# Attention phase: patch embedding moved one image ahead, V given its own PSUM bank, per-bank score handshakes, and patch loads two images ahead

A Trainium2 kernel in raw Bass, reviewed for correctness before it was run.

## The reference

~~~python
import numpy as np
import jax
import jax.numpy as jnp
def _softmax(x, axis=-1):
    return jax.nn.softmax(x, axis=axis)
def _gelu(x):
    return jax.nn.gelu(x, approximate=True)
def _silu(x):
    return jax.nn.silu(x)
def _sigmoid(x):
    return jax.nn.sigmoid(x)
def _layernorm(x, axis=-1, eps=1e-05):
    m = jnp.mean(x, axis=axis, keepdims=True)
    v = jnp.var(x, axis=axis, keepdims=True)
    return (x - m) / jnp.sqrt(v + eps)
def _scatter_add(tgt, idx, src, axis=0):
    return tgt.at[idx].add(src)
def _segment_sum(src, seg, n):
    return jax.ops.segment_sum(src, seg, n)
kernel_name = 'mk_early_fusion_d1_tok_img768_r4_19c204'
def setup_inputs(seed: int=0):
    np.random.seed(seed)
    _w = jnp.asarray
    def _rec_inputs():
        import jax
        import jax.numpy as jnp
        _rk = jax.random.key(seed)
        x = -0.000222058 + 0.999998 * jax.random.normal(jax.random.fold_in(_rk, 1), (16, 3, 96, 96), jnp.float32)
        txt = 0.00118357 + 0.999382 * jax.random.normal(jax.random.fold_in(_rk, 2), (16, 77, 192), jnp.float32)
        return (x, txt)
    x, txt = _rec_inputs()
    def _L0_tok_setup():
        import jax, jax.numpy as jnp
        import numpy as np
        B, C, H, W = (32, 3, 128, 128)
        PH, PW = (16, 16)
        EMBED = 192
        PATCH_DIM = C * PH * PW
        key = jax.random.key(seed)
        k1, k2, k3 = jax.random.split(key, 3)
        x = jax.random.normal(k1, (B, C, H, W), dtype=jnp.float32)
        proj_w = jax.random.normal(k2, (EMBED, PATCH_DIM), dtype=jnp.float32) * PATCH_DIM ** (-0.5)
        proj_b = jax.random.normal(k3, (EMBED,), dtype=jnp.float32) * 0.01
        return {'x': x, 'proj_w': proj_w, 'proj_b': proj_b}
    _L0_tok_all = _L0_tok_setup()
    _L0_tok_in = {k: v for k, v in _L0_tok_all.items() if k in ('proj_w', 'proj_b')}
    del _L0_tok_all
    def _L0_attn_setup():
        import jax, jax.numpy as jnp
        import numpy as np
        B, N, C = (32, 577, 192)
        H = 12
        D = C // H
        key = jax.random.key(seed)
        ks = jax.random.split(key, 4)
        x = jax.random.normal(ks[0], (B, N, C), dtype=jnp.float32)
        w_qkv = jax.random.normal(ks[1], (C, 3 * C), dtype=jnp.float32) * C ** (-0.5)
        b_qkv = jnp.zeros((3 * C,), dtype=jnp.float32)
        scale = jnp.ones((H,), dtype=jnp.float32) * D ** (-0.5)
        w_proj = jax.random.normal(ks[2], (C, C), dtype=jnp.float32) * C ** (-0.5)
        b_proj = jnp.zeros((C,), dtype=jnp.float32)
        return {'x': x, 'w_qkv': w_qkv, 'b_qkv': b_qkv, 'scale': scale, 'w_proj': w_proj, 'b_proj': b_proj}
    _L0_attn_all = _L0_attn_setup()
    _L0_attn_in = {k: v for k, v in _L0_attn_all.items() if k in ('w_qkv', 'b_qkv', 'scale', 'w_proj', 'b_proj')}
    del _L0_attn_all
    def _L0_ffn_setup():
        import jax, jax.numpy as jnp
        import numpy as np
        E = 16
        D = 192
        K = D // 2
        SI = 2 * D
        B, N = (8, 1024)
        def _moe_mlp(x, gw, uw, dw):
            return jax.nn.silu(x @ gw) * (x @ uw) @ dw
        key = jax.random.key(seed)
        ks = jax.random.split(key, 20)
        s = lambda fan_in: 1.0 / np.sqrt(fan_in)
        inp = {}
        inp['hidden_states'] = jax.random.normal(ks[0], (B, N, D), jnp.float32)
        inp['posembed'] = jax.random.normal(ks[1], (E, D), jnp.float32)
        inp['pos_w'] = jax.random.uniform(ks[2], (D, D), jnp.float32, -s(D), s(D))
        inp['pos_b'] = jax.random.uniform(ks[3], (D,), jnp.float32, -s(D), s(D))
        inp['gate_w'] = jax.random.uniform(ks[4], (D, D), jnp.float32, -s(D), s(D))
        inp['gate_b'] = jax.random.uniform(ks[5], (D,), jnp.float32, -s(D), s(D))
        inp['eg_w'] = jax.random.uniform(ks[6], (E, K, D), jnp.float32, -s(K), s(K))
        inp['eu_w'] = jax.random.uniform(ks[7], (E, K, D), jnp.float32, -s(K), s(K))
        inp['ed_w'] = jax.random.uniform(ks[8], (E, D, D), jnp.float32, -s(D), s(D))
        inp['sg_w'] = jax.random.uniform(ks[9], (D, SI), jnp.float32, -s(D), s(D))
        inp['su_w'] = jax.random.uniform(ks[10], (D, SI), jnp.float32, -s(D), s(D))
        inp['sd_w'] = jax.random.uniform(ks[11], (SI, D), jnp.float32, -s(SI), s(SI))
        inp['ln_g'] = jnp.ones((D,), jnp.float32)
        inp['ln_b'] = jnp.zeros((D,), jnp.float32)
        inp['m1_w'] = jax.random.uniform(ks[12], (D, D), jnp.float32, -s(D), s(D))
        inp['m1_b'] = jax.random.uniform(ks[13], (D,), jnp.float32, -s(D), s(D))
        inp['m2_w'] = jax.random.uniform(ks[14], (D, D), jnp.float32, -s(D), s(D))
        inp['m2_b'] = jax.random.uniform(ks[15], (D,), jnp.float32, -s(D), s(D))
        return inp
    _L0_ffn_all = _L0_ffn_setup()
    _L0_ffn_in = {k: v for k, v in _L0_ffn_all.items() if k in ('posembed', 'pos_w', 'pos_b', 'gate_w', 'gate_b', 'eg_w', 'eu_w', 'ed_w', 'sg_w', 'su_w', 'sd_w', 'ln_g', 'ln_b', 'm1_w', 'm1_b', 'm2_w', 'm2_b')}
    del _L0_ffn_all
    return {'x': x, 'txt': txt, 'L0_tok_proj_w': _L0_tok_in['proj_w'], 'L0_tok_proj_b': _L0_tok_in['proj_b'], 'L0_attn_w_qkv': _L0_attn_in['w_qkv'], 'L0_attn_b_qkv': _L0_attn_in['b_qkv'], 'L0_attn_scale': _L0_attn_in['scale'], 'L0_attn_w_proj': _L0_attn_in['w_proj'], 'L0_attn_b_proj': _L0_attn_in['b_proj'], 'L0_ffn_posembed': _L0_ffn_in['posembed'], 'L0_ffn_pos_w': _L0_ffn_in['pos_w'], 'L0_ffn_pos_b': _L0_ffn_in['pos_b'], 'L0_ffn_gate_w': _L0_ffn_in['gate_w'], 'L0_ffn_gate_b': _L0_ffn_in['gate_b'], 'L0_ffn_eg_w': _L0_ffn_in['eg_w'], 'L0_ffn_eu_w': _L0_ffn_in['eu_w'], 'L0_ffn_ed_w': _L0_ffn_in['ed_w'], 'L0_ffn_sg_w': _L0_ffn_in['sg_w'], 'L0_ffn_su_w': _L0_ffn_in['su_w'], 'L0_ffn_sd_w': _L0_ffn_in['sd_w'], 'L0_ffn_ln_g': _L0_ffn_in['ln_g'], 'L0_ffn_ln_b': _L0_ffn_in['ln_b'], 'L0_ffn_m1_w': _L0_ffn_in['m1_w'], 'L0_ffn_m1_b': _L0_ffn_in['m1_b'], 'L0_ffn_m2_w': _L0_ffn_in['m2_w'], 'L0_ffn_m2_b': _L0_ffn_in['m2_b']}
def reference(x, txt, L0_tok_proj_w, L0_tok_proj_b, L0_attn_w_qkv, L0_attn_b_qkv, L0_attn_scale, L0_attn_w_proj, L0_attn_b_proj, L0_ffn_posembed, L0_ffn_pos_w, L0_ffn_pos_b, L0_ffn_gate_w, L0_ffn_gate_b, L0_ffn_eg_w, L0_ffn_eu_w, L0_ffn_ed_w, L0_ffn_sg_w, L0_ffn_su_w, L0_ffn_sd_w, L0_ffn_ln_g, L0_ffn_ln_b, L0_ffn_m1_w, L0_ffn_m1_b, L0_ffn_m2_w, L0_ffn_m2_b):
    import jax
    import jax.numpy as jnp
    def _L0_tok_ref(x, proj_w, proj_b):
        import jax, jax.numpy as jnp
        import numpy as np
        B, C, H, W = (32, 3, 128, 128)
        PH, PW = (16, 16)
        EMBED = 192
        PATCH_DIM = C * PH * PW
        b, c, h, w = x.shape
        nh, nw = (h // PH, w // PW)
        patches = x.reshape(b, c, nh, PH, nw, PW)
        patches = patches.transpose(0, 2, 4, 1, 3, 5).reshape(b, nh * nw, c * PH * PW)
        out = jnp.einsum('blp,ep->ble', patches, proj_w) + proj_b
        return out
    def _L0_attn_ref(x, w_qkv, b_qkv, scale, w_proj, b_proj):
        import jax, jax.numpy as jnp
        import numpy as np
        B, N, C = (32, 577, 192)
        H = 12
        D = C // H
        b, n, c = x.shape
        h = scale.shape[0]
        d = c // h
        qkv = (x @ w_qkv + b_qkv).reshape(b, n, 3, h, d)
        q = qkv[:, :, 0]
        k = qkv[:, :, 1]
        v = qkv[:, :, 2]
        attn = jnp.einsum('bihd,bjhd->bhij', q, k) * scale[None, :, None, None]
        if n > 1:
            mask = jnp.zeros((n, n), dtype=bool).at[1:, 1:].set(jnp.eye(n - 1, dtype=bool))
            attn = jnp.where(mask[None, None], -jnp.inf, attn)
        attn = jax.nn.softmax(attn, axis=-1)
        out = jnp.einsum('bhij,bjhd->bihd', attn, v).reshape(b, n, c)
        return out @ w_proj + b_proj
    def _L0_ffn_ref(hidden_states, posembed, pos_w, pos_b, gate_w, gate_b, eg_w, eu_w, ed_w, sg_w, su_w, sd_w, ln_g, ln_b, m1_w, m1_b, m2_w, m2_b):
        import jax, jax.numpy as jnp
        import numpy as np
        E = 16
        D = 192
        K = D // 2
        SI = 2 * D
        B, N = (8, 1024)
        def _moe_mlp(x, gw, uw, dw):
            return jax.nn.silu(x @ gw) * (x @ uw) @ dw
        pe = jax.nn.softmax(posembed @ pos_w + pos_b, axis=-1)
        y = _moe_mlp(hidden_states, sg_w, su_w, sd_w)
        for i in range(E):
            gate_feature = hidden_states * pe[i] @ gate_w + gate_b
            gate_weight, gate_idx = jax.lax.top_k(gate_feature, K)
            gate_weight = jax.nn.softmax(gate_weight, axis=-1)
            gathered = jnp.take_along_axis(hidden_states, gate_idx, axis=-1)
            y = y + _moe_mlp(gathered * gate_weight, eg_w[i], eu_w[i], ed_w[i])
        mu = jnp.mean(y, axis=-1, keepdims=True)
        var = jnp.mean(jnp.square(y - mu), axis=-1, keepdims=True)
        yn = (y - mu) * jax.lax.rsqrt(var + 1e-06) * ln_g + ln_b
        return jax.nn.silu(yn @ m1_w + m1_b) @ m2_w + m2_b
    h = _L0_tok_ref(x, L0_tok_proj_w, L0_tok_proj_b)
    h = jnp.concatenate([h, txt], axis=1)
    h = h + _L0_attn_ref(_layernorm(h, axis=-1), L0_attn_w_qkv, L0_attn_b_qkv, L0_attn_scale, L0_attn_w_proj, L0_attn_b_proj)
    h = h + _L0_ffn_ref(_layernorm(h, axis=-1), L0_ffn_posembed, L0_ffn_pos_w, L0_ffn_pos_b, L0_ffn_gate_w, L0_ffn_gate_b, L0_ffn_eg_w, L0_ffn_eu_w, L0_ffn_ed_w, L0_ffn_sg_w, L0_ffn_su_w, L0_ffn_sd_w, L0_ffn_ln_g, L0_ffn_ln_b, L0_ffn_m1_w, L0_ffn_m1_b, L0_ffn_m2_w, L0_ffn_m2_b)
    return h
_drawn_inputs = setup_inputs
def setup_inputs(seed=0):
    import zlib
    import numpy as np
    out = dict(_drawn_inputs(seed))
    spreads = {'L0_attn_b_qkv': (0.0, 0.1),
     'L0_attn_scale': (0.25, 0.2),
     'L0_attn_b_proj': (0.0, 0.1),
     'L0_ffn_ln_g': (1.0, 0.2),
     'L0_ffn_ln_b': (0.0, 0.449)}
    factors = {'L0_tok_proj_b': 8.0,
     'L0_ffn_posembed': 8.0,
     'L0_ffn_pos_w': 8.0,
     'L0_ffn_pos_b': 22.76,
     'L0_ffn_gate_w': 8.0,
     'L0_ffn_gate_b': 8.0,
     'L0_ffn_eg_w': 8.0,
     'L0_ffn_eu_w': 8.0,
     'L0_ffn_ed_w': 8.0,
     'L0_ffn_m1_b': 4.347}
    for name, (base, spread) in spreads.items():
        noise = np.random.default_rng([zlib.crc32(name.encode()), seed]).standard_normal(out[name].shape)
        drawn = base * np.exp(spread * noise) if base else spread * noise
        out[name] = jnp.asarray(drawn.astype(out[name].dtype))
    for name, factor in factors.items():
        out[name] = (out[name] * factor).astype(out[name].dtype)
    return out
~~~

## The kernel before

This version passed the check below.

Parts that the change does not touch are left out, as marked.

~~~python
from contextlib import ExitStack
import concourse.bass as bass
from concourse import mybir
F32 = mybir.dt.float32
BF16 = mybir.dt.bfloat16
U16 = mybir.dt.uint16
U8 = mybir.dt.uint8
ALU = mybir.AluOpType
ACT = mybir.ActivationFunctionType
AX_X = mybir.AxisListType.X
IMAGES, CHANNELS, SIDE, PATCH = 16, 3, 96, 16
PATCHES = (SIDE // PATCH) ** 2
TEXT = 77
TOK = PATCHES + TEXT
TOKENS = IMAGES * TOK
PDIM = CHANNELS * PATCH * PATCH
PCH = PDIM // 128
D = 192
HALF = D // 2
HEADS, DH = 12, 16
HG = HEADS // 4
EXPERTS = 16
TOP = D // 2
ROUNDS = TOP // 8
SHARED = 2 * D
GRP = 4
BPT = EXPERTS // GRP
COLS = GRP * TOP
TILE = 128
OCT = 16
PER = TILE // OCT
LO, HI = 16, D // 16
STEP = 120
TILES = (TOKENS - TILE) // STEP + 1
assert (TILES - 1) * STEP + TILE == TOKENS
KINDS = 2 * PER + 1
LOW_P = 32
UNITS = EXPERTS + SHARED // D
NEG = -3.0e38
MASKED = -1.0e30
EPS1, EPS2 = 1e-5, 1e-6
def build(nc, patches, txt, w_patch, b_patch, w_qk, scale, w_v, w_o, pos_t, w_pos, w_gate, b_gate, w_shared,
          w_sdown, w_exp, w_down, w_m1, w_m2, cols, ident_in, place_in, code_in, mask_in, out):
    tok_d = nc.dram_tensor("tok_d", [TOKENS, D], F32, kind="Internal").ap()
    norm_d = nc.dram_tensor("norm_d", [TOKENS, D], F32, kind="Internal").ap()
    normt_d = nc.dram_tensor("normt_d", [HALF, 2, TOKENS], F32, kind="Internal").ap()
    digit_d = nc.dram_tensor("digit_d", [2, 2, 2, TILE, COLS], BF16, kind="Internal").ap()
    with ExitStack() as ctx:
        def sb(name, shape, dt=F32):
            return ctx.enter_context(nc.sbuf_tensor(name, shape, dt))
        def sem(name):
            return ctx.enter_context(nc.semaphore(name))
# ... lines 53 to 64 left out
        ps = ctx.enter_context(nc.psum_tensor("ps", [128, 8, 512], F32))
# ... lines 66 to 73 left out
def attention(nc, patches, txt, w_patch, b_patch, w_qk, scale, w_v, w_o, pos_t, w_pos, w_gate, b_gate, mask_in,
              tok_d, norm_d, normt_d, ident, wgate, powers, ps, late, late_in, early_consts):
    with ExitStack() as ctx:
        def sb(name, shape, dt=F32):
            return ctx.enter_context(nc.sbuf_tensor(name, shape, dt))
        def sem(name):
            return ctx.enter_context(nc.semaphore(name))
        wpatch = sb("wpatch", [128, PCH, D])
        bpatch = sb("bpatch", [1, D])
        wqk = sb("wqk", [128, 2, 2 * HG, 128])
        scl = sb("scl", [128, HG, 4])
        wv = sb("wv", [128, 2, D])
        wo = sb("wo", [128, 2, D])
        post = sb("post", [HALF + 1, 2, EXPERTS])
# ... lines 88 to 94 left out
        identb = sb("identb", [128, 128], BF16)
        ones = sb("ones", [1, 128])
        patch = sb("patch", [128, 2, PCH, PATCHES])
        h = sb("h", [TOK, 2, D])
        hkept = sb("hkept", [TOK, 2, D])
        xn = sb("xn", [TOK, D])
        xt = sb("xt", [128, 2, TOK])
        qt = sb("qt", [128, HG, TOK])
        kz = sb("kz", [128, HG, 4, TOK])
        v = sb("v", [TOK, D])
        prob = sb("prob", [TOK, HEADS, TOK])
# ... lines 106 to 116 left out
        rstd = sb("rstd", [TOK, 2])
        nmax = sb("nmax", [TOK, HEADS])
        rsum = sb("rsum", [TOK, HEADS])
        rinv = sb("rinv", [TOK, HEADS])
# ... lines 121 to 124 left out
        setup_act = sem("setup_act")
        patch_in = (sem("even_patch_in"), sem("odd_patch_in"))
        text_in = (sem("even_text_in"), sem("odd_text_in"))
        embedded, tokens_ready, kept = sem("embedded"), sem("tokens_ready"), sem("kept")
        stats1, var1, ve1, rstd1, normed = sem("stats1"), sem("var1"), sem("ve1"), sem("rstd1"), sem("normed")
        x_turned, xt_ready = sem("x_turned"), sem("xt_ready")
        q_done, q_ready = sem("q_done"), sem("q_ready")
        k_done, k_ready = sem("k_done"), sem("k_ready")
        v_done, v_ready = sem("v_done"), sem("v_ready")
        scored, max_ready = sem("scored"), sem("max_ready")
        probs = sem("probs")
        probs_turned = sem("probs_turned")
        turned_act, turned_vec = sem("turned_act"), sem("turned_vec")
        mixed, rinv_ready, o_ready = sem("mixed"), sem("rinv_ready"), sem("o_ready")
        o_turned, ot_ready = sem("o_turned"), sem("ot_ready")
        projected, h2_ready = sem("projected"), sem("h2_ready")
        stats2, var2, ve2, rstd2, hs_ready = sem("stats2"), sem("var2"), sem("ve2"), sem("rstd2"), sem("hs_ready")
        hs_turned, hst_ready = sem("hs_turned"), sem("hst_ready")
        tok_out, norm_out, normt_out = sem("tok_out"), sem("norm_out"), sem("normt_out")
        passed = sem("passed")
        EMBED_B, Q_B, K_B, SCORE_B, OUT_B = 0, 1, 2, 3, 6
        early = early_consts + [(wpatch, w_patch), (bpatch, b_patch), (wqk, w_qk), (scl, scale), (wv, w_v), (wo, w_o),
                                (post, pos_t), (wpos, w_pos), (gatew, w_gate), (mask, mask_in), (wgate, b_gate)]
        EARLY = 16 * len(early)
        def steady(eng):
            eng.sem_inc(passed, 1)
        def slots(eng, slot):
            slot(0, 0, 0, None, None)
            slot(1, 1, 1, 0, None)
            with eng.Fori(0, (IMAGES - 2) // 2) as pair:
                for par in range(2):
                    k = pair * 2 + 2 + par
                    slot(k, par, k, k - 1, k - 2)
            slot(IMAGES, 0, None, IMAGES - 1, IMAGES - 2)
            slot(IMAGES + 1, 1, None, None, IMAGES - 1)
        def loads(i, par):
            return 8 * (i - par) + 16
        def later(i):
            return not (isinstance(i, int) and i == 0)
        def turn_view(bank):
            return ps[0:HALF, bank, 256:512].rearrange("p (k j) -> p k j", k=2)[:, :, 0:TOK]
        def out_view(k=None):
            return ps[0:HALF, OUT_B, 0:256].rearrange("p (k j) -> p k j", k=2)[:, :, 0:TOK]
        def heads_view(bank):
            return bank.rearrange("p (c j) -> p c j", c=HG)
        def quad_view(c):
            return ps[0:TOK, SCORE_B + c, 0:4 * TOK].rearrange("p (h j) -> p h j", h=4)
        block = ctx.enter_context(nc.Block())
        @block.sync
        def _(sp):
            def load(a, par):
                if not isinstance(a, int) or a >= 2:
                    sp.wait_ge(embedded, a - 1)
                    steady(sp)
                sp.dma_start(patch[:, par], patches[a]).then_inc(patch_in[par], 16)
                if not isinstance(a, int) or a >= 2:
                    sp.wait_ge(kept, a - 1)
                    steady(sp)
                    sp.wait_ge(normed, a - 1)
                    steady(sp)
                sp.dma_start(h[PATCHES:TOK, par, :], txt[a]).then_inc(text_in[par], 16)
            for dst, src in early:
                if dst is scl:
                    sp.dma_start(scl[:], bass.AP(tensor=scale.tensor, offset=0, ap=[[0, 128], [4, HG], [1, 4]])).then_inc(early_in, 16)
                elif dst is wgate:
                    sp.dma_start(wgate[HALF:HALF + 1, 1, :, :],
                                 bass.AP(tensor=b_gate.tensor, offset=0, ap=[[0, 1], [0, EXPERTS], [1, D]])).then_inc(early_in, 16)
                else:
                    sp.dma_start(dst[:], src).then_inc(early_in, 16)
            load(0, 0)
            for dst, src in late:
                sp.dma_start(dst[:], src).then_inc(late_in, 16)
            def slot(k, par, a, b, c):
                if a is not None and not (isinstance(a, int) and a == IMAGES - 1):
                    load(a + 1, 1 - par)
                if c is not None:
                    sp.wait_ge(h2_ready, c + 1)
                    steady(sp)
                    sp.dma_start(tok_d[bass.ds(c * TOK, TOK), :], h2[:]).then_inc(tok_out, 16)
                    sp.wait_ge(hs_ready, c + 1)
                    steady(sp)
                    sp.dma_start(norm_d[bass.ds(c * TOK, TOK), :], hs[:]).then_inc(norm_out, 16)
                    sp.wait_ge(hst_ready, c + 1)
                    steady(sp)
                    sp.dma_start(normt_d[:, :, bass.ds(c * TOK, TOK)], hst[:]).then_inc(normt_out, 16)
            slot(0, 0, 0, None, None)
            slot(1, 1, 1, 0, None)
            with sp.Fori(0, (IMAGES - 4) // 2) as pair:
                for par in range(2):
                    k = pair * 2 + 2 + par
                    slot(k, par, k, k - 1, k - 2)
            for k in range(IMAGES - 2, IMAGES + 2):
                slot(k, k % 2, k if k < IMAGES else None, k - 1, k - 2)
            sp.wait_ge(tok_out, 16 * IMAGES)
            sp.wait_ge(norm_out, 16 * IMAGES)
            sp.wait_ge(normt_out, 16 * IMAGES)
            sp.wait_ge(late_in, 16 * len(late))
        @block.gpsimd
        def _(pool):
            nc.gpsimd.memset(kz[:], 0.0).then_inc(zeroed, 1)
            pool.wait_ge(early_in, EARLY)
            def spread(i, n, var, ready, done, m):
                pool.wait_ge(var, i + 1)
                steady(pool)
                nc.gpsimd.tensor_scalar(ve[:, n:n + 1], m[:, 1:2], 1.0, EPS1, ALU.mult, ALU.add).then_inc(ready, 1)
                pool.wait_ge(ready, i + 1)
                nc.gpsimd.tensor_tensor(rstd[:, n:n + 1], ve[:, n:n + 1], powers[0:TOK, 0:1], ALU.pow).then_inc(done, 1)
            def slot(k, par, a, b, c):
# ... lines 233 to 236 left out
                if a is not None:
                    pool.wait_ge(normed, a + 1)
                    steady(pool)
                    nc.gpsimd.tensor_copy(hkept[:, par, :], h[:, par, :]).then_inc(kept, 1)
            slots(pool, slot)
        @block.scalar
        def _(act):
            act.wait_ge(early_in, EARLY)
            nc.scalar.activation(maskb[:], mask[:], ACT.Copy).then_inc(setup_act, 1)
            nc.scalar.activation(identb[:], ident[:], ACT.Copy).then_inc(setup_act, 1)
            act.wait_ge(setup_vec, 2)
            nc.scalar.activation(pe_row[:], ps[0:EXPERTS, 0, 0:D], ACT.Exp, bias=pstat[:, 0:1],
                                 accum_out=pstat[:, 1:2]).then_inc(setup_act, 1)
            act.wait_ge(setup_pe, 2)
            nc.scalar.activation(pe_col[:], ps[0:HALF, 1, 0:2 * EXPERTS].rearrange("p (c e) -> p c e", c=2),
                                 ACT.Copy).then_inc(setup_act, 1)
            def slot(k, par, a, b, c):
                if a is not None:
                    act.wait_ge(embedded, a + 1)
                    if not isinstance(a, int) or a >= 2:
                        act.wait_ge(kept, a - 1)
                        act.wait_ge(normed, a - 1)
                    nc.scalar.activation(h[0:PATCHES, par, :], ps[0:PATCHES, EMBED_B, 0:D], ACT.Copy).then_inc(tokens_ready, 1)
                if c is not None:
                    act.wait_ge(o_turned, c + 1)
                    nc.scalar.activation(ot[0:HALF, :, :], out_view(), ACT.Copy).then_inc(ot_ready, 1)
                if a is not None:
                    act.wait_ge(x_turned, a + 1)
                    nc.scalar.activation(xt[0:HALF, :, :], turn_view(EMBED_B), ACT.Copy).then_inc(xt_ready, 1)
                if b is not None:
                    act.wait_ge(max_ready, b + 1)
                    for hd in range(HEADS):
                        ins = nc.scalar.activation(prob[:, hd, :],
                                                   ps[0:TOK, SCORE_B + hd // 4, (hd % 4) * TOK:(hd % 4 + 1) * TOK],
                                                   ACT.Exp, bias=nmax[:, hd:hd + 1], accum_out=rsum[:, hd:hd + 1])
                        if hd % 4 == 3:
                            ins.then_inc(probs, 1)
                if c is not None:
                    act.wait_ge(hs_turned, c + 1)
                    if later(c):
                        act.wait_ge(normt_out, 16 * c)
                    nc.scalar.activation(hst[:], out_view(), ACT.Copy).then_inc(hst_ready, 1)
                if b is not None:
                    act.wait_ge(probs_turned, 3 * b + 3)
                    nc.scalar.activation(probt[:, 8:12, :], quad_view(2), ACT.Copy).then_inc(turned_act, 1)
                if a is not None:
                    act.wait_ge(v_done, a + 1)
                    if b is not None:
                        act.wait_ge(mixed, b + 1)
                    nc.scalar.activation(v[:], ps[0:TOK, EMBED_B, 0:D], ACT.Copy).then_inc(v_ready, 1)
            slots(act, slot)
        @block.vector
        def _(dve):
            nc.vector.memset(xt[HALF:128, :, :], 1.0).then_inc(zeroed, 1)
            nc.vector.memset(ot[HALF:128, :, :], 1.0).then_inc(zeroed, 1)
            nc.vector.memset(ones[:], 1.0).then_inc(zeroed, 1)
            dve.wait_ge(early_in, EARLY)
            nc.vector.tensor_tensor(
                wqk[:, :, 0:HG, :].rearrange("p k c (h d) -> p k (c h) d", h=4),
                wqk[:, :, 0:HG, :].rearrange("p k c (h d) -> p k (c h) d", h=4),
                bass.AP(tensor=scl[:].tensor, offset=scl[:].offset,
                        ap=[list(scl[:].ap[0]), [0, 2], [1, HEADS], [0, 32]]), ALU.mult).then_inc(setup_vec, 1)
            dve.wait_ge(setup_pe, 1)
            nc.vector.tensor_reduce(pstat[:, 0:1], ps[0:EXPERTS, 0, 0:D], AX_X, ALU.max, negate=True).then_inc(setup_vec, 1)
            dve.wait_ge(setup_act, 3)
            nc.vector.reciprocal(pstat[:, 2:3], pstat[:, 1:2]).then_inc(setup_vec, 1)
# ... lines 303 to 307 left out
                steady(dve)
                nc.vector.bn_aggr(m[:], bstats[:]).then_inc(var, 1)
            def norm(i, src, m, done, n, dst, ready):
                dve.wait_ge(done, i + 1)
                nc.vector.tensor_scalar(dst[:], src, m[:, 0:1], rstd[:, n:n + 1], ALU.subtract, ALU.mult).then_inc(ready, 1)
            def slot(k, par, a, b, c):
                if a is not None:
                    dve.wait_ge(tokens_ready, a + 1)
                    dve.wait_ge(text_in[par], loads(a, par))
                    stats(a, h[:, par, :], bst, mv, stats1, var1)
                    norm(a, h[:, par, :], mv, rstd1, 0, xn, normed)
                if b is not None:
                    dve.wait_ge(scored, b + 1)
                    nc.vector.tensor_reduce(nmax[:], ps[0:TOK, SCORE_B:SCORE_B + HG, 0:4 * TOK].rearrange("p c (h j) -> p c h j", h=4),
                                            AX_X, ALU.max, negate=True).then_inc(max_ready, 1)
                if c is not None:
                    dve.wait_ge(projected, c + 1)
                    dve.wait_ge(kept, c + 1)
                    if later(c):
                        dve.wait_ge(tok_out, 16 * c)
                    nc.vector.tensor_tensor(h2[:], ps[0:TOK, OUT_B, 256:256 + D], hkept[:, par, :], ALU.add).then_inc(h2_ready, 1)
                    dve.wait_ge(h2_ready, c + 1)
                    stats(c, h2[:], bst2, mv2, stats2, var2)
                if a is not None:
                    dve.wait_ge(q_done, a + 1)
                    nc.vector.tensor_copy(qt[:], ps[:, Q_B, 0:HG * TOK].rearrange("p (c j) -> p c j", c=HG)).then_inc(q_ready, 1)
                if c is not None:
                    if later(c):
                        dve.wait_ge(norm_out, 16 * c)
                    norm(c, h2[:], mv2, rstd2, 1, hs, hs_ready)
                if a is not None:
                    dve.wait_ge(k_done, a + 1)
                    for j in range(4):
                        ins = nc.vector.tensor_copy(kz[32 * j:32 * j + 32, :, j, :], heads_view(ps[32 * j:32 * j + 32, K_B, 0:HG * TOK]))
                        ins.then_inc(k_ready, 1)
                if b is not None:
                    for c4 in range(2):
                        dve.wait_ge(probs_turned, 3 * b + c4 + 1)
                        nc.vector.tensor_copy(probt[:, 4 * c4:4 * c4 + 4, :], quad_view(c4)).then_inc(turned_vec, 1)
                    dve.wait_ge(probs, 3 * b + 3)
                    nc.vector.reciprocal(rinv[:], rsum[:]).then_inc(rinv_ready, 1)
                    dve.wait_ge(rinv_ready, b + 1)
                    dve.wait_ge(mixed, b + 1)
                    nc.vector.tensor_tensor(o[:].rearrange("p (h d) -> p h d", h=HEADS),
                                            ps[0:TOK, SCORE_B, 0:D].rearrange("p (h d) -> p h d", h=HEADS),
                                            bass.AP(tensor=rinv[:].tensor, offset=rinv[:].offset,
                                                    ap=[list(rinv[:].ap[0]), [1, HEADS], [0, DH]]),
                                            ALU.mult).then_inc(o_ready, 1)
            slots(dve, slot)
            dve.wait_ge(setup_act, 4)
            for e in range(EXPERTS):
                for k in range(2):
                    nc.vector.tensor_scalar(wgate[0:HALF, k, e, :], gatew[:, k, :], pe_col[:, k, e:e + 1], None,
                                            ALU.mult).then_inc(setup_vec, 1)
        @block.tensor
        def _(pe):
            pe.wait_ge(early_in, EARLY)
            for k in range(2):
                last = nc.tensor.matmul(ps[0:EXPERTS, 0, 0:D], post[0:HALF + k, k, :], wpos[0:HALF + k, k, :],
                                        start=(k == 0), stop=(k == 1))
            last.then_inc(setup_pe, 1)
            pe.wait_ge(setup_vec, 4)
            for k in range(2):
                last = nc.tensor.transpose(ps[0:HALF, 1, EXPERTS * k:EXPERTS * (k + 1)], pe_row[:, HALF * k:HALF * (k + 1)],
                                           ident[0:EXPERTS, 0:EXPERTS])
            last.then_inc(setup_pe, 1)
            pe.wait_ge(setup_act, 4)
            pe.wait_ge(zeroed, 4)
            def turn(src, bank, at):
                for k in range(2):
                    last = nc.tensor.transpose(ps[0:HALF, bank, at + 128 * k:at + 128 * k + TOK], src[:, HALF * k:HALF * (k + 1)],
                                               ident[0:TOK, 0:TOK])
                return last
            def turn_probs(b, c):
                pe.wait_ge(probs, 3 * b + c + 1)
                for j in range(4):
                    last = nc.tensor.transpose(ps[0:TOK, SCORE_B + c, j * TOK:(j + 1) * TOK], prob[:, 4 * c + j, :],
                                               ident[0:TOK, 0:TOK])
                last.then_inc(probs_turned, 1)
            def project_heads(w, bank, done):
                for c in range(HG):
                    for k in range(2):
                        last = nc.tensor.matmul(ps[:, bank, c * TOK:(c + 1) * TOK], wqk[:, k, HG * w + c, :], xt[:, k, :],
                                                start=(k == 0), stop=(k == 1))
                last.then_inc(done, 1)
            def slot(k, par, a, b, c):
                if a is not None:
                    pe.wait_ge(patch_in[par], loads(a, par))
                    if later(a):
                        pe.wait_ge(v_ready, a)
                    for ch in range(PCH):
                        nc.tensor.matmul(ps[0:PATCHES, EMBED_B, 0:D], patch[:, par, ch, :], wpatch[:, ch, :], start=(ch == 0),
                                         stop=False)
                    nc.tensor.matmul(ps[0:PATCHES, EMBED_B, 0:D], ones[0:1, 0:PATCHES], bpatch[:], start=False,
                                     stop=True).then_inc(embedded, 1)
                if c is not None:
                    pe.wait_ge(o_ready, c + 1)
                    if later(c):
                        pe.wait_ge(hst_ready, c)
                    turn(o, OUT_B, 0).then_inc(o_turned, 1)
                if b is not None:
                    if later(b):
                        pe.wait_ge(o_ready, b)
                    for q in range(HG):
                        nc.tensor.matmul(ps[0:TOK, SCORE_B + q, 0:4 * TOK], identb[0:TOK, 0:TOK], maskb[:], start=True, stop=False)
                    pe.wait_ge(q_ready, b + 1)
                    pe.wait_ge(k_ready, 4 * b + 4)
                    for q in range(HG):
                        last = nc.tensor.matmul(ps[0:TOK, SCORE_B + q, 0:4 * TOK], qt[:, q, :], kz[:, q, :, :], start=False,
                                                stop=True)
                    last.then_inc(scored, 1)
                if c is not None:
                    pe.wait_ge(ot_ready, c + 1)
                    for k2 in range(2):
                        last = nc.tensor.matmul(ps[0:TOK, OUT_B, 256:256 + D], ot[:, k2, :], wo[:, k2, :], start=(k2 == 0),
                                                stop=(k2 == 1))
                    last.then_inc(projected, 1)
                if a is not None:
                    pe.wait_ge(normed, a + 1)
                    turn(xn, EMBED_B, 256).then_inc(x_turned, 1)
                    pe.wait_ge(xt_ready, a + 1)
                    project_heads(0, Q_B, q_done)
                    project_heads(1, K_B, k_done)
                if b is not None:
                    turn_probs(b, 0)
                if a is not None:
                    for k2 in range(2):
                        last = nc.tensor.matmul(ps[0:TOK, EMBED_B, 0:D], xt[:, k2, :], wv[:, k2, :], start=(k2 == 0), stop=(k2 == 1))
                    last.then_inc(v_done, 1)
                if b is not None:
                    turn_probs(b, 1)
                if c is not None:
                    pe.wait_ge(hs_ready, c + 1)
                    turn(hs, OUT_B, 0).then_inc(hs_turned, 1)
                if b is not None:
                    turn_probs(b, 2)
                    pe.wait_ge(turned_act, b + 1)
                    pe.wait_ge(turned_vec, 2 * b + 2)
                    pe.wait_ge(v_ready, b + 1)
                    for hd in range(HEADS):
                        last = nc.tensor.matmul(ps[0:TOK, SCORE_B, hd * DH:(hd + 1) * DH], probt[:, hd, :],
                                                v[:, hd * DH:(hd + 1) * DH], start=True, stop=True)
                    last.then_inc(mixed, 1)
            slots(pe, slot)
FINAL_ACT = {1: 0, 3: 1, 5: 2, 8: 3, 12: 4}
FINAL_PE = {4: 0, 7: 1, 11: 2}
FINAL_POOL = {0: 0, 2: 1, 9: 2, 13: 3}
PREPARE = 9
MISC_B, LOOK_B, XG_B, GU_B, Y_B, CODE_B = 0, 1, 3, 4, 5, 6
def units_of(m):
    first = [(0, None, 0), (1, None, 1)] if m == 0 else []
    return first + [(2 + GRP * m + j, GRP * m + j, None) for j in range(GRP)]
def unit_spots(m):
    n = len(units_of(m))
    return [3 + 3 * j for j in range(n)] if n == 4 else [2 + 2 * j for j in range(n)]
def gate_spots():
    return {3: (0, 0), 6: (0, 1), 11: (1, 0), 14: (1, 1)}
def experts(nc, sb, sem, tok_d, norm_d, normt_d, digit_d, out, ident, wgate, wshared, wsdown, wexp, wdown,
            wm1, wm2, colv, place, powers, codef, ps):
# ... lines 467 to 526 left out
    TABLE = 16 * PER
    def steady(eng):
        eng.sem_inc(passed, 1)
    def slots(eng, slot):
        slot(0, 0, False)
        slot(0, 1, True)
        slot(0, 2, True)
        with eng.Fori(0, TILES - 2) as t:
            slot(t, 3, True)
            for g in range(3):
                slot(t + 1, g, True)
        slot(TILES - 2, 3, True)
        for g in range(BPT):
            slot(TILES - 1, g, True)
    def last_tile(t):
        return isinstance(t, int) and t == TILES - 1
    def gates_of(t, g):
        if g % 2 == 0 or last_tile(t):
            return {}
        return {o: (g - 1 + b, pair) for o, (b, pair) in gate_spots().items()}
    def gated_before(t, g):
        return 2 * BPT * t + 2 * BPT + (4 if g in (2, 3) and not last_tile(t) else 0)
    with nc.Block() as block:
        @block.sync
        def _(sp):
# ... lines 552 to 558 left out
            def build_table(t, part):
                sp.wait_ge(split, t + 1)
                if not (isinstance(t, int) and t == 0):
                    sp.wait_ge(looked, OCT * BPT * t - OCT // 2 * (1 - part))
                steady(sp)
# ... lines 564 to 572 left out
            def slot(t, g, mlp):
# ... lines 574 to 584 left out
                steady(sp)
                if not isinstance(n, int) or n >= 2:
                    sp.wait_ge(code_done, OCT * n - OCT)
                    steady(sp)
# ... lines 589 to 597 left out
                if g == 3:
# ... lines 599 to 601 left out
                    if not last_tile(t):
                        build_table(t + 1, 0)
            slots(sp, slot)
            sp.wait_ge(out_done, 16 * TILES)
        @block.vector
        def _(dve):
# ... lines 608 to 611 left out
            def slot(t, g, mlp):
                n, par = t * BPT + g, g % 2
                for pair in range(2):
                    dve.wait_ge(keys_ready, 2 * n + pair + 1)
                    if pair == 0 and mlp:
                        dve.wait_ge(weights_ready, n - 1)
                    steady(dve)
                    done = 0
                    two = [2 * pair, 2 * pair + 1]
                    for r in range(ROUNDS):
                        at = slice(8 * r, 8 * r + 8)
                        for x, e in enumerate(two):
                            if r:
                                dve.wait_ge(chain, done - 1 + x)
                            nc.vector.max(vals[:, par, e, at], keys[:, g, e, :]).then_inc(chain, 1)
                        done += 2
                        for x, e in enumerate(two):
# ... lines 629 to 637 left out
                    dve.wait_ge(chain, done)
                    if pair == 0:
                        nc.vector.drain()
                    else:
                        nc.vector.tensor_scalar(ntop[:, par, :], vals[:, par, :, 0], -1.0, None, ALU.mult)
                        if mlp:
# ... lines 644 to 647 left out
                    dve.sem_clear(chain)
            slots(dve, slot)
        @block.scalar
        def _(act):
            def keys_out(t, g, pair):
                act.wait_ge(gated, 2 * (t * BPT + g) + pair + 1)
                nc.scalar.activation(keys[:, g, 2 * pair:2 * pair + 2, :],
                                     ps[:, MISC_B, 0:2 * D].rearrange("p (e f) -> p e f", e=2),
                                     ACT.Copy).then_inc(keys_ready, 1)
            def turned_out(n):
                act.wait_ge(x_turned, n + 1)
                nc.scalar.activation(xwt[:], ps[0:TOP, MISC_B, :].rearrange("p (e j) -> p e j", e=GRP),
                                     ACT.Copy).then_inc(xwt_ready, 1)
            def prepare(n, par):
                act.wait_ge(ranked, n + 1)
                if not isinstance(n, int) or n >= 2:
                    act.wait_ge(digits_out, 16 * n - 16)
                nc.scalar.activation(dcode[:, par, :, 1, :], digits[:, par, :, :], ACT.Copy).then_inc(plain, 1)
            def exponentials(n, par, e):
                if e == 0 and (not isinstance(n, int) or n >= 2):
                    act.wait_ge(weighted, n - 1)
                ins = nc.scalar.activation(ew[:, par, e, :], vals[:, par, e, :], ACT.Exp, bias=ntop[:, par, e:e + 1],
# ... lines 670 to 672 left out
            def code_out(n, o, first):
                act.wait_ge(code_done, OCT * n + o + 1)
                if not first or o >= 4:
                    act.wait_ge(picked_ready, OCT * n + o - 3)
                nc.scalar.activation(code[:, o % 4], ps[:, CODE_B:CODE_B + 2, 0:COLS], ACT.Relu).then_inc(code_ready, 1)
            def slot(t, g, mlp):
                n, par = t * BPT + g, g % 2
                m = (g - 1) % BPT
                tm = t if g else t - 1
                units = units_of(m) if mlp else []
                spots = unit_spots(m)
                gates = gates_of(t, g)
                for o in range(OCT):
                    act.wait_ge(looked, OCT * n + o + 1)
                    if mlp or o >= 4:
                        act.wait_ge(picked_ready, OCT * n + o - 3)
                    nc.scalar.activation(looked_s[:, o % 4, :], ps[:, LOOK_B + o % 2, 0:COLS], ACT.Copy).then_inc(looked_out, 1)
                    if o + 2 < OCT:
                        code_out(n, o + 2, not mlp)
# ... lines 692 to 699 left out
                    for (u, e, half), spot in zip(units, spots):
                        if spot == o:
                            activate(tm, u, e)
                    if g == 2 and o in FINAL_ACT and not (isinstance(t, int) and t == 0):
                        final(t - 1, FINAL_ACT[o])
                if not (last_tile(t) and g == BPT - 1):
                    code_out(n + 1, 0, False)
                    code_out(n + 1, 1, False)
                scale_out(n, par)
                if mlp and m == BPT - 1:
                    y_taken(tm)
            def activate(tm, u, e):
                act.wait_ge(gate_up, UNITS * tm + u + 1)
                if u >= 2 or not isinstance(tm, int):
                    act.wait_ge(hidden, UNITS * tm + u - 1 if u else UNITS * tm)
                gu = ps[0:HALF, GU_B, :].rearrange("p (a c j) -> p a c j", a=2, c=2)
                nc.scalar.activation(tanh_s[:, u % 2], gu[:, 0], ACT.Tanh, scale=0.5)
                nc.scalar.activation(gu_s[:, u % 2], gu, ACT.Copy).then_inc(activated, 1)
            def scale_out(n, par):
                act.wait_ge(placed, OCT * n + OCT)
# ... lines 720 to 726 left out
            def y_taken(t):
                act.wait_ge(downed, UNITS * t + UNITS)
                if not (isinstance(t, int) and t == 0):
                    act.wait_ge(yn_ready, t)
                nc.scalar.activation(y[:], ps[:, Y_B, 0:D], ACT.Copy, scale=0.5, accum_out=st[:, 0:1]).then_inc(y_out, 1)
            def final(t, step):
                if step == 0:
# ... lines 734 to 753 left out
                if step == 4:
                    act.wait_ge(m2_done, t + 1)
                    if not (isinstance(t, int) and t == 0):
                        act.wait_ge(fin_ready, t)
                    nc.scalar.activation(m2s[:], ps[:, MISC_B, 0:D], ACT.Copy, scale=0.5).then_inc(m2_out, 1)
            nc.scalar.activation(codew[:], codef[:], ACT.Copy).then_inc(b_codew, 1)
            for g in range(BPT):
                for pair in range(2):
# ... lines 762 to 775 left out
        def _(pool):
# ... lines 777 to 794 left out
            def hide(tm, u):
                pool.wait_ge(activated, UNITS * tm + u + 1)
                if u >= 2 or not isinstance(tm, int):
                    pool.wait_ge(downed, UNITS * tm + u - 1 if u else UNITS * tm)
                nc.gpsimd.tensor_tensor(prod_s[:, u % 2], gu_s[:, u % 2, 0], gu_s[:, u % 2, 1], ALU.mult).then_inc(half_hidden, 1)
                pool.wait_ge(half_hidden, 2 * UNITS * tm + 2 * u + 1)
# ... lines 801 to 870 left out
        def _(pe):
            def gate(t, g, pair):
                before = 2 * (t * BPT + g) + pair
                if not isinstance(before, int) or before:
# ... lines 875 to 959 left out
            def slot(t, g, mlp):
# ... lines 961 to 968 left out
                for o in range(OCT):
                    if g == 0 and o in (0, OCT // 2):
                        pe.wait_ge(table_in[1 if o else 0], TABLE * t + TABLE)
                    look(n, o, not mlp)
                    if o == 1 and mlp:
# ... lines 974 to 1020 left out
def kernel(**inputs):
# ... lines 1022 to 1072 left out
    for name, a in arrays.items():
        a = np.ascontiguousarray(a)
        maps[f"in_{name}"] = a
        args[name] = nc.dram_tensor(f"in_{name}", a.shape, _mybir.dt.from_np(a.dtype), kind="ExternalInput").ap()
    out = nc.dram_tensor("out_0", (TOKENS, D), F32, kind="ExternalOutput").ap()
# ... lines 1078 to 1081 left out
~~~

## The change

The change shortens the critical path of the three-stage attention pipeline. The patch embedding of image a+1 is computed inside slot a, right after the Q and K projections, so a slot no longer opens by waiting for its own embedding. V moves from the embedding bank to the unused bank 7, and patches are loaded two images ahead while text stays one ahead. Scores are handed over one PSUM bank at a time, so the row maximum and the exponentials start before all three banks are scored.

~~~diff
--- before.py
+++ after.py
@@ -141,23 +141,27 @@
         stats2, var2, ve2, rstd2, hs_ready = sem("stats2"), sem("var2"), sem("ve2"), sem("rstd2"), sem("hs_ready")
         hs_turned, hst_ready = sem("hs_turned"), sem("hst_ready")
         tok_out, norm_out, normt_out = sem("tok_out"), sem("norm_out"), sem("normt_out")
         passed = sem("passed")
-        EMBED_B, Q_B, K_B, SCORE_B, OUT_B = 0, 1, 2, 3, 6
+        EMBED_B, Q_B, K_B, SCORE_B, OUT_B, V_B = 0, 1, 2, 3, 6, 7
         early = early_consts + [(wpatch, w_patch), (bpatch, b_patch), (wqk, w_qk), (scl, scale), (wv, w_v), (wo, w_o),
                                 (post, pos_t), (wpos, w_pos), (gatew, w_gate), (mask, mask_in), (wgate, b_gate)]
         EARLY = 16 * len(early)
         def steady(eng):
             eng.sem_inc(passed, 1)
         def slots(eng, slot):
             slot(0, 0, 0, None, None)
             slot(1, 1, 1, 0, None)
-            with eng.Fori(0, (IMAGES - 2) // 2) as pair:
+            with eng.Fori(0, (IMAGES - 4) // 2) as pair:
                 for par in range(2):
                     k = pair * 2 + 2 + par
                     slot(k, par, k, k - 1, k - 2)
+            slot(IMAGES - 2, 0, IMAGES - 2, IMAGES - 3, IMAGES - 4)
+            slot(IMAGES - 1, 1, IMAGES - 1, IMAGES - 2, IMAGES - 3)
             slot(IMAGES, 0, None, IMAGES - 1, IMAGES - 2)
             slot(IMAGES + 1, 1, None, None, IMAGES - 1)
+        def among(i):
+            return not isinstance(i, int) or i < IMAGES
         def loads(i, par):
             return 8 * (i - par) + 16
         def later(i):
             return not (isinstance(i, int) and i == 0)
@@ -171,13 +175,14 @@
             return ps[0:TOK, SCORE_B + c, 0:4 * TOK].rearrange("p (h j) -> p h j", h=4)
         block = ctx.enter_context(nc.Block())
         @block.sync
         def _(sp):
-            def load(a, par):
+            def load_patches(a, par):
                 if not isinstance(a, int) or a >= 2:
                     sp.wait_ge(embedded, a - 1)
                     steady(sp)
                 sp.dma_start(patch[:, par], patches[a]).then_inc(patch_in[par], 16)
+            def load_text(a, par):
                 if not isinstance(a, int) or a >= 2:
                     sp.wait_ge(kept, a - 1)
                     steady(sp)
                     sp.wait_ge(normed, a - 1)
@@ -190,14 +195,18 @@
                     sp.dma_start(wgate[HALF:HALF + 1, 1, :, :],
                                  bass.AP(tensor=b_gate.tensor, offset=0, ap=[[0, 1], [0, EXPERTS], [1, D]])).then_inc(early_in, 16)
                 else:
                     sp.dma_start(dst[:], src).then_inc(early_in, 16)
-            load(0, 0)
+            load_patches(0, 0)
+            load_text(0, 0)
+            load_patches(1, 1)
             for dst, src in late:
                 sp.dma_start(dst[:], src).then_inc(late_in, 16)
             def slot(k, par, a, b, c):
-                if a is not None and not (isinstance(a, int) and a == IMAGES - 1):
-                    load(a + 1, 1 - par)
+                if a is not None and among(a + 2):
+                    load_patches(a + 2, par)
+                if a is not None and among(a + 1):
+                    load_text(a + 1, 1 - par)
                 if c is not None:
                     sp.wait_ge(h2_ready, c + 1)
                     steady(sp)
                     sp.dma_start(tok_d[bass.ds(c * TOK, TOK), :], h2[:]).then_inc(tok_out, 16)
@@ -206,16 +215,9 @@
                     sp.dma_start(norm_d[bass.ds(c * TOK, TOK), :], hs[:]).then_inc(norm_out, 16)
                     sp.wait_ge(hst_ready, c + 1)
                     steady(sp)
                     sp.dma_start(normt_d[:, :, bass.ds(c * TOK, TOK)], hst[:]).then_inc(normt_out, 16)
-            slot(0, 0, 0, None, None)
-            slot(1, 1, 1, 0, None)
-            with sp.Fori(0, (IMAGES - 4) // 2) as pair:
-                for par in range(2):
-                    k = pair * 2 + 2 + par
-                    slot(k, par, k, k - 1, k - 2)
-            for k in range(IMAGES - 2, IMAGES + 2):
-                slot(k, k % 2, k if k < IMAGES else None, k - 1, k - 2)
+            slots(sp, slot)
             sp.wait_ge(tok_out, 16 * IMAGES)
             sp.wait_ge(norm_out, 16 * IMAGES)
             sp.wait_ge(normt_out, 16 * IMAGES)
             sp.wait_ge(late_in, 16 * len(late))
@@ -249,29 +251,32 @@
                                  accum_out=pstat[:, 1:2]).then_inc(setup_act, 1)
             act.wait_ge(setup_pe, 2)
             nc.scalar.activation(pe_col[:], ps[0:HALF, 1, 0:2 * EXPERTS].rearrange("p (c e) -> p c e", c=2),
                                  ACT.Copy).then_inc(setup_act, 1)
+            def embedding_out(a, par):
+                act.wait_ge(embedded, a + 1)
+                if not isinstance(a, int) or a >= 2:
+                    act.wait_ge(kept, a - 1)
+                    act.wait_ge(normed, a - 1)
+                nc.scalar.activation(h[0:PATCHES, par, :], ps[0:PATCHES, EMBED_B, 0:D], ACT.Copy).then_inc(tokens_ready, 1)
             def slot(k, par, a, b, c):
-                if a is not None:
-                    act.wait_ge(embedded, a + 1)
-                    if not isinstance(a, int) or a >= 2:
-                        act.wait_ge(kept, a - 1)
-                        act.wait_ge(normed, a - 1)
-                    nc.scalar.activation(h[0:PATCHES, par, :], ps[0:PATCHES, EMBED_B, 0:D], ACT.Copy).then_inc(tokens_ready, 1)
                 if c is not None:
                     act.wait_ge(o_turned, c + 1)
                     nc.scalar.activation(ot[0:HALF, :, :], out_view(), ACT.Copy).then_inc(ot_ready, 1)
                 if a is not None:
                     act.wait_ge(x_turned, a + 1)
                     nc.scalar.activation(xt[0:HALF, :, :], turn_view(EMBED_B), ACT.Copy).then_inc(xt_ready, 1)
                 if b is not None:
-                    act.wait_ge(max_ready, b + 1)
                     for hd in range(HEADS):
+                        if hd % 4 == 0:
+                            act.wait_ge(max_ready, HG * b + hd // 4 + 1)
                         ins = nc.scalar.activation(prob[:, hd, :],
                                                    ps[0:TOK, SCORE_B + hd // 4, (hd % 4) * TOK:(hd % 4 + 1) * TOK],
                                                    ACT.Exp, bias=nmax[:, hd:hd + 1], accum_out=rsum[:, hd:hd + 1])
                         if hd % 4 == 3:
                             ins.then_inc(probs, 1)
+                if a is not None and among(a + 1):
+                    embedding_out(a + 1, 1 - par)
                 if c is not None:
                     act.wait_ge(hs_turned, c + 1)
                     if later(c):
                         act.wait_ge(normt_out, 16 * c)
@@ -282,9 +287,10 @@
                 if a is not None:
                     act.wait_ge(v_done, a + 1)
                     if b is not None:
                         act.wait_ge(mixed, b + 1)
-                    nc.scalar.activation(v[:], ps[0:TOK, EMBED_B, 0:D], ACT.Copy).then_inc(v_ready, 1)
+                    nc.scalar.activation(v[:], ps[0:TOK, V_B, 0:D], ACT.Copy).then_inc(v_ready, 1)
+            embedding_out(0, 0)
             slots(act, slot)
         @block.vector
         def _(dve):
             nc.vector.memset(xt[HALF:128, :, :], 1.0).then_inc(zeroed, 1)
@@ -316,11 +322,12 @@
                     dve.wait_ge(text_in[par], loads(a, par))
                     stats(a, h[:, par, :], bst, mv, stats1, var1)
                     norm(a, h[:, par, :], mv, rstd1, 0, xn, normed)
                 if b is not None:
-                    dve.wait_ge(scored, b + 1)
-                    nc.vector.tensor_reduce(nmax[:], ps[0:TOK, SCORE_B:SCORE_B + HG, 0:4 * TOK].rearrange("p c (h j) -> p c h j", h=4),
-                                            AX_X, ALU.max, negate=True).then_inc(max_ready, 1)
+                    for q in range(HG):
+                        dve.wait_ge(scored, HG * b + q + 1)
+                        nc.vector.tensor_reduce(nmax[:, 4 * q:4 * q + 4], quad_view(q), AX_X, ALU.max,
+                                                negate=True).then_inc(max_ready, 1)
                 if c is not None:
                     dve.wait_ge(projected, c + 1)
                     dve.wait_ge(kept, c + 1)
                     if later(c):
@@ -389,18 +396,18 @@
                     for k in range(2):
                         last = nc.tensor.matmul(ps[:, bank, c * TOK:(c + 1) * TOK], wqk[:, k, HG * w + c, :], xt[:, k, :],
                                                 start=(k == 0), stop=(k == 1))
                 last.then_inc(done, 1)
+            def embed(a, par):
+                pe.wait_ge(patch_in[par], loads(a, par))
+                if later(a):
+                    pe.wait_ge(tokens_ready, a)
+                for ch in range(PCH):
+                    nc.tensor.matmul(ps[0:PATCHES, EMBED_B, 0:D], patch[:, par, ch, :], wpatch[:, ch, :], start=(ch == 0),
+                                     stop=False)
+                nc.tensor.matmul(ps[0:PATCHES, EMBED_B, 0:D], ones[0:1, 0:PATCHES], bpatch[:], start=False,
+                                 stop=True).then_inc(embedded, 1)
             def slot(k, par, a, b, c):
-                if a is not None:
-                    pe.wait_ge(patch_in[par], loads(a, par))
-                    if later(a):
-                        pe.wait_ge(v_ready, a)
-                    for ch in range(PCH):
-                        nc.tensor.matmul(ps[0:PATCHES, EMBED_B, 0:D], patch[:, par, ch, :], wpatch[:, ch, :], start=(ch == 0),
-                                         stop=False)
-                    nc.tensor.matmul(ps[0:PATCHES, EMBED_B, 0:D], ones[0:1, 0:PATCHES], bpatch[:], start=False,
-                                     stop=True).then_inc(embedded, 1)
                 if c is not None:
                     pe.wait_ge(o_ready, c + 1)
                     if later(c):
                         pe.wait_ge(hst_ready, c)
@@ -412,11 +419,10 @@
                         nc.tensor.matmul(ps[0:TOK, SCORE_B + q, 0:4 * TOK], identb[0:TOK, 0:TOK], maskb[:], start=True, stop=False)
                     pe.wait_ge(q_ready, b + 1)
                     pe.wait_ge(k_ready, 4 * b + 4)
                     for q in range(HG):
-                        last = nc.tensor.matmul(ps[0:TOK, SCORE_B + q, 0:4 * TOK], qt[:, q, :], kz[:, q, :, :], start=False,
-                                                stop=True)
-                    last.then_inc(scored, 1)
+                        nc.tensor.matmul(ps[0:TOK, SCORE_B + q, 0:4 * TOK], qt[:, q, :], kz[:, q, :, :], start=False,
+                                                stop=True).then_inc(scored, 1)
                 if c is not None:
                     pe.wait_ge(ot_ready, c + 1)
                     for k2 in range(2):
                         last = nc.tensor.matmul(ps[0:TOK, OUT_B, 256:256 + D], ot[:, k2, :], wo[:, k2, :], start=(k2 == 0),
@@ -427,13 +433,17 @@
                     turn(xn, EMBED_B, 256).then_inc(x_turned, 1)
                     pe.wait_ge(xt_ready, a + 1)
                     project_heads(0, Q_B, q_done)
                     project_heads(1, K_B, k_done)
+                    if among(a + 1):
+                        embed(a + 1, 1 - par)
                 if b is not None:
                     turn_probs(b, 0)
                 if a is not None:
+                    if later(a):
+                        pe.wait_ge(v_ready, a)
                     for k2 in range(2):
-                        last = nc.tensor.matmul(ps[0:TOK, EMBED_B, 0:D], xt[:, k2, :], wv[:, k2, :], start=(k2 == 0), stop=(k2 == 1))
+                        last = nc.tensor.matmul(ps[0:TOK, V_B, 0:D], xt[:, k2, :], wv[:, k2, :], start=(k2 == 0), stop=(k2 == 1))
                     last.then_inc(v_done, 1)
                 if b is not None:
                     turn_probs(b, 1)
                 if c is not None:
@@ -447,8 +457,9 @@
                     for hd in range(HEADS):
                         last = nc.tensor.matmul(ps[0:TOK, SCORE_B, hd * DH:(hd + 1) * DH], probt[:, hd, :],
                                                 v[:, hd * DH:(hd + 1) * DH], start=True, stop=True)
                     last.then_inc(mixed, 1)
+            embed(0, 0)
             slots(pe, slot)
 FINAL_ACT = {1: 0, 3: 1, 5: 2, 8: 3, 12: 4}
 FINAL_PE = {4: 0, 7: 1, 11: 2}
 FINAL_POOL = {0: 0, 2: 1, 9: 2, 13: 3}
~~~

## The check

The check is the build for the chip, then a run in the instruction-level simulator with its race detector on. The run must end, and the outputs must be finite and agree with the reference within bounds. The ways it can end:

A. it passes
B. a data race: two accesses to the same memory (SBUF, PSUM or DRAM) that nothing orders, a PSUM bank conflict among them
C. a semaphore race: a wait that different increments can meet, or an increment or clear that is not ordered with a wait and can change what the wait sees
D. deadlock or hang: instructions wait on each other for ever, whether the build finds the cycle, the simulator stops, or the run times out
E. NaN or inf turns up in an output or on the way
F. wrong values: finite, but they differ from the reference by more than the check allows
G. a read of memory that was never written or still holds another tile's data, or an access out of bounds
H. the build refuses the kernel: no space, an operand or instruction that the hardware rules do not allow, or a check of the builder such as low-precision accumulation
I. the chip stops the program with an error

## The review, before the run

**Bank 0 (`EMBED_B`).** PE writes the embedding in columns 0:192 and the turned `xn` from column 256. ACT reads both, and DVE touches the bank only in setup, before `pe.wait_ge(setup_act, 4)`.
- `embed(a+1)` comes after `pe.wait_ge(xt_ready, a + 1)`, so ACT has finished `turn_view`. It also waits for `tokens_ready >= a+1`, so the previous embedding has been read.
- The next `turn(xn, ...)` waits for `normed >= a+2`. DVE reaches that only after `tokens_ready >= a+2`, so ACT's read of the new embedding is over.
- No accumulation group is open when another `start=True` clears the bank's bits.

**Bank 7 (`V_B`).** No other attention code shown uses it; setup uses banks 0 and 1. PE overwrites it after `pe.wait_ge(v_ready, a)`. ACT writes `v` after `mixed >= b+1`, so the mix of image a-1 has finished with the old `v`.

**Score banks 3 to 5.** `scored` and `max_ready` each rise by 3 per image.
- The waits are `HG * b + q + 1` and `HG * b + hd // 4 + 1`. For b=15 the last is 48 = 16·3.
- While DVE reduces bank 4, ACT reads bank 3 and PE may write bank 5. These are distinct banks, which the Trainium skill's page "PSUM — Partial Sum Buffer" says run without collision.
- `turn_probs(b, q)` waits for `probs`, which follows `max_ready` for that same bank.
- `nmax` columns are disjoint per q. DVE rewrites them for the next image only after its own wait `probs >= 3*b+3`.
- The mask matmul still waits for `o_ready >= b`.

**`h` and `hkept`.** `embedding_out(a+1)` waits for `kept >= a` and `normed >= a`, so image a-1 of the same parity is finished. `load_text(a+1)` has the same two waits. The order of `hkept` against the residual add depends on pool lines not shown, but neither pool's slot body nor DVE's order around it changed.

**`xt` and `xn`.** V now reads `xt` after `embed(a+1)`. ACT rewrites `xt` only in slot a+1, after its own wait `v_done >= a+1`. DVE rewrites `xn` after its own `q_done` wait of the previous slot, which follows PE's turn.

**`patch`.** `load_patches(a+2, par)` waits for `embedded >= a+1`, so `embed(a)` has read the buffer.
- Images 0 and 1 load ahead of the slots, 2 and 3 in slots 0 and 1, 4 to 15 in slots 2 to 13: 16 loads, 8 per parity.
- `loads(3, 1)` = 32 and `loads(4, 0)` = 48, matching 16 per DMA.
- Text loads are image 0 plus 1 to 15 in slots 0 to 14.

**Loop bounds.** `Fori(0, 6)` gives k = 2..13, so the largest symbolic `a + 2` is 15, within `patches`. Slots 14 and 15 have integer indices, so `among` stops the load of 16 and `embed(16)`. All engines now share the one `slots` function.

**Deadlock.** The new edges in slot k are:
- PE's `embed(k+1)` needs patches that SP issued in slot k-1 and the `tokens_ready` that ACT raised in slot k-1.
- ACT's `embedding_out(k+1)` needs PE's `embedded >= k+2`. PE raises it before it waits for `probs`, without needing any later ACT work of slot k.
- `kept >= k` comes from pool slot k-1. If that copy follows the second-norm spread there, it needs DVE slot k-1 only through the residual add and the `bn_aggr` after it.
- SP's slot k loads need `embed(k)` from PE slot k-1 and `kept`/`normed` of image k-1.
- V's `v_ready >= k` comes from ACT slot k-1.

Every edge points to an earlier slot or an earlier step. For start-up, `embed(0, 0)` and `embedding_out(0, 0)` need only the first DMAs and setup.

**Build and numerics.** No new SBUF tensor or semaphore is added. The reduction takes [113, 4, 113] into [113, 4] with the same `negate`. The arithmetic is unchanged.

**Least trust:** the hoisted `embed(a + 1, 1 - par)` with `embedding_out`, since bank 0, `h` and three engines' orders meet there. The waits quoted above close each hazard found.

A 0.91, B 0.03, C 0.01, D 0.02, E 0.003, F 0.01, G 0.005, H 0.01, I 0.002.

Forecast: A

## The result

The version passed the check.

## Which parts matter

Each of these was run through the same check:

- the change without its part at lines 431 to 451 (from `if b is not None:`) of the kernel before: deadlocked ("DeadlockException: Deadlock detected! / simulate(): machine quiescent with 52 timeline(s) still parked — deadlock: /   core 0 I-224: parked on SemWait { wait: SyncWait { sync_type: semaphore, id: 114, ant_name: Some("var1"), wait_mode: sem_ge_imm, wait_value: Some(1), wait_reg: None }, receive_overhead_ns: 8 }")

## Why

The embedding now sits in a different place in the PE and ACT streams, and its patch loads in a different place on SP, so the main question is whether every wait still has a producer that runs early enough.

**Who raises `embedded`.** In code order on ACT, `embedding_out(0, 0)` comes just before `slots(act, slot)`, and `embedding_out(a + 1, 1 - par)` comes inside slot a. On PE, `embed(0, 0)` comes just before `slots(pe, slot)`, and `embed(a + 1, 1 - par)` comes after `project_heads(1, K_B, k_done)`.
- PE reaches the embedding of image a+1 needing only `patch_in`, `tokens_ready >= a+1` and its own earlier steps. ACT raised that `tokens_ready` in the slot before, or before the slots when a is 0.
- ACT's exponentials precede its `embedding_out` in the slot. PE has already issued the scores those exponentials need.
- Each of these edges therefore points to an earlier step.

**The run with a part left out.** That part holds both calls of `embed`, the `v_ready` wait and the move of V's matmul to `V_B`. The removal of the old in-slot embedding stays in force, so nothing raises `embedded`. The tool shows one wait parked on `var1` with value 1.
- By the code, `pool.wait_ge(var, i + 1)` in `spread` waits for DVE's `bn_aggr`.
- Earlier in the same DVE slot stands `dve.wait_ge(tokens_ready, a + 1)`.
- `tokens_ready` comes from ACT, which first executes `act.wait_ge(embedded, a + 1)`.
- The chain ends at a missing increment; it is not a cycle. The message names only `var1`; the rest is read from the code.

**Bank 0.** PE writes the embedding and the turned `xn` there, and ACT reads both.
- `pe.wait_ge(xt_ready, a + 1)` precedes `embed(a + 1)`, so ACT has finished with `turn_view`.
- `pe.wait_ge(tokens_ready, a)`, called with a+1, keeps the previous embedding until ACT has copied it.
- The next turn waits for `normed`, which DVE reaches only after `tokens_ready` for that image.
- Placing `embed` between the turn and the `xt_ready` wait would let PE write the bank while ACT reads it (not run).

**V's bank.** With the next embedding issued before V is computed, V could not stay in columns 0:192 of bank 0 with the waits as they are. It would overwrite an embedding that ACT may not have read, since nothing would order that write against ACT's read (not run). Bank 7 removes the conflict, and `pe.wait_ge(v_ready, a)` protects V's own reuse.

**Score counts.** `scored` and `max_ready` now rise by three per image, and both waits were rescaled: `HG * b + q + 1` and `HG * b + hd // 4 + 1`. For b = 15 the last value is 48 = 16 × 3. A wait left at `b + 1` would be met for image 2 by the third increment, which belongs to image 0 (not run).

**Buffers and ends.** `load_patches(a + 2, par)` waits for `embedded >= a + 1`, which means `embed(a)` has read that parity's buffer. `Fori(0, (IMAGES - 4) // 2)` gives k = 2 to 13, so the largest symbolic `a + 2` is 15. Slots 14 and 15 use plain integers, so `among` drops the loads past image 15 and the embedding of image 16. With the old loop end, k would reach 15 symbolically and ask for images 16 and 17 (not run).

**Not settled.** The one ablation removes several edits at once. Read with the code, it shows that the calls are needed. It says nothing separate about the bank move, the `v_ready` wait or the per-bank handshake. The order of pool's `hkept` copy against DVE's residual add depends partly on lines left out above. No timing is shown, so any speed gain is also unsettled.

## On a chip

The new overlap can put ACT, DVE and PE on neighbouring score banks at once, and the skill page "PSUM — Partial Sum Buffer" says that different banks run clean while a shared bank and quadrant raises an error. The waits shown keep different engines' accesses to one bank apart, but no run on a chip is shown, so real timing and any speed gain stay open.

## The review in hindsight

The forecast was right. The deciding step was the deadlock list: "PE raises it before it waits for `probs`, without needing any later ACT work of slot k", together with the start-up line that `embed(0, 0)` and `embedding_out(0, 0)` "need only the first DMAs and setup". The run with a part left out touches that place, among others: without the two calls of `embed`, the chain from `embedded` through `tokens_ready` to `var1` never starts.

The counts were also worked with numbers: 48 for the last score wait, 16 patch loads with 8 per parity, and 15 as the largest symbolic image.

One point can be spelled out. The review says of the `hkept` order that "neither pool's slot body nor DVE's order around it changed". DVE's single reduction just before the residual add became three, each with its own wait. The copy into `hkept` and the add keep their relative places, so the statement holds.

The review also explains why bank 7 is safe without saying why V had to leave bank 0 once the next embedding was issued first. That omission does not weaken its argument that bank 7 is safe.

## What to carry to other kernels

When a stage is moved one iteration ahead in a pipeline, check that the call before the loop and the call inside it both exist on the engine that raises the semaphore. The message from the run with those calls, among other edits, left out names a semaphore downstream of the missing one, so follow such a message back to the first increment that nothing makes. The PSUM skill page puts collisions at bank and quadrant, so check every other tenant of a bank when the moved stage shares one.
